# A change to a kernel

A Trainium2 kernel in raw Bass. Each change is traced through the code before it is run; then its result is given, and at the end why.

## The inputs

The reference program's inputs, by name, type and shape:

~~~text
x: float32 [128, 32, 256]
ctx_1024: float32 [128, 257, 256]
mask_1x1xSxS2_bk0: bool [1, 1, 32, 257]
L0_xattn_Wq: float32 [256, 256]
L0_xattn_bq: float32 [256]
L0_xattn_Wk: float32 [256, 256]
L0_xattn_bk: float32 [256]
L0_xattn_Wv: float32 [256, 256]
L0_xattn_bv: float32 [256]
L0_xattn_Wo: float32 [256, 256]
L0_xattn_bo: float32 [256]
L0_attn_W_in: float32 [256, 1024]
L0_attn_b_in: float32 [1024]
L0_attn_conv_w: float32 [512, 1, 4]
L0_attn_conv_b: float32 [512]
L0_attn_A: float32 [512, 16]
L0_attn_C: float32 [512, 16]
L0_attn_Dp: float32 [512]
L0_attn_W_out: float32 [512, 256]
L0_attn_b_out: float32 [256]
L0_ffn_gate_w: float32 [16, 256]
L0_ffn_e_bias: float32 [16]
L0_ffn_gate_proj: float32 [16, 128, 256]
L0_ffn_up_proj: float32 [16, 128, 256]
L0_ffn_down_proj: float32 [16, 256, 128]
L0_ffn_shared_gate_w: float32 [128, 256]
L0_ffn_shared_up_w: float32 [128, 256]
L0_ffn_shared_down_w: float32 [256, 128]
~~~

## The kernel

This version passes the check below. Parts that the changes do not touch are left out, as marked.

~~~python
import concourse.bass as bass
from concourse import mybir
from concourse.alu_op_type import AluOpType as ALU
from contextlib import ExitStack
F32 = mybir.dt.float32
F32R = mybir.dt.float32r
ACT = mybir.ActivationFunctionType
AX = mybir.AxisListType.X
P = 128
BATCH, SEQ, DM = 128, 32, 256
KEYS = 257
HEADS, DK = 16, 16
TOK = BATCH * SEQ
NT = TOK // P
CH = DM // P
BLK = 512
NB = TOK // BLK
TPB = BLK // P
BPB = BLK // SEQ
# ... lines 20 to 29 left out
PAIRS = BATCH // 2
PK = 2 * KEYS
WIN = 258
K_UNITS = tuple((lo, cols, o) for lo, cols in ((0, WIN), (WIN, PK - WIN)) for o in range(CH))
def wait(eng, sem, count):
    if isinstance(count, int) and count <= 0:
        return
    eng.wait_ge(sem, count)
# ... lines 38 to 52 left out
def split_matmul(nc, out, lhs, rhs, start, stop, **kw):
    nc.tensor.matmul(out, lhs[0], rhs[0], start=start, stop=False, **kw)
    nc.tensor.matmul(out, lhs[1], rhs[0], start=False, stop=False, **kw)
    return nc.tensor.matmul(out, lhs[0], rhs[1], start=False, stop=stop, **kw)
class Mem:
    def __init__(self, nc, ctx, tag):
        self.nc, self.ctx, self.tag = nc, ctx, tag
    def sb(self, name, shape, dt=F32):
        return self.ctx.enter_context(self.nc.sbuf_tensor(f"{self.tag}_{name}", shape, dt))
    def ps(self, name, shape=(P, 512)):
        return self.ctx.enter_context(self.nc.psum_tensor(f"{self.tag}_{name}", list(shape), F32))
    def sem(self, name):
        return self.ctx.enter_context(self.nc.semaphore(f"{self.tag}_{name}"))
def inverse_deviation(nc, m, c):
    ve, sd = m.sb("ve", [P, NT]), m.sb("sd", [P, NT])
    var_ready, sqrt_ready, rstd_ready = m.sem("var_ready"), m.sem("sqrt_ready"), m.sem("rstd_ready")
    def on_dve(dve):
        nc.vector.tensor_scalar(ve[:, :], c["mv"][:, :, 1], EPS, None, ALU.add).then_inc(var_ready, 1)
        dve.wait_ge(sqrt_ready, 1)
        nc.vector.reciprocal(c["rstd"][:, :], sd[:, :]).then_inc(rstd_ready, 1)
# ... lines 73 to 77 left out
class NormStage:
# ... lines 79 to 82 left out
    def normalise(self, dve, n):
        c = self.c
        wait(dve, self.tp_ready, n)
        for t in range(TPB):
            ti = n * TPB + t
            last = self.nc.vector.tensor_scalar(
                self.xn[:, t * DM:(t + 1) * DM], c["x_tok"][:, bass.ds(ti, 1), :].rearrange("p a d -> p (a d)"),
                c["mv"][:, bass.ds(ti, 1), 0], c["rstd"][:, bass.ds(ti, 1)], ALU.subtract, ALU.mult)
        last.then_inc(self.xn_ready, 1)
    def transposes(self, pe, n):
# ... lines 93 to 95 left out
        for ci in range(CH):
            for t in range(TPB):
                last = self.nc.tensor.transpose(self.tp[ci][:, t * P:(t + 1) * P],
                                                self.xn[:, t * DM + ci * P:t * DM + (ci + 1) * P],
# ... lines 100 to 106 left out
    def low(self, dve, n):
        for ci in range(CH):
            cols = bass.ds(n * BLK, BLK)
            dve.wait_ge(self.hi_ready, n * CH + ci + 1)
            self.nc.vector.tensor_tensor(self.xTl[:, ci, cols], self.tp[ci][:, :],
                                         self.xTh[:, ci, cols].bitcast(F32), ALU.subtract
# ... lines 113 to 115 left out
def set_up(nc, a, c):
    with ExitStack() as ctx:
        m = Mem(nc, ctx, "set")
        w_raw = m.sb("w_raw", [P, 3, CH, DM])
        mask_i = m.sb("mask_i", [P, KEYS], mybir.dt.int32)
        mask_f = m.sb("mask_f", [P, KEYS])
        keep = m.sb("keep", [P, 3])
        fours = m.sb("fours", [64, 16])
        stats = m.sb("stats", [P, NT, 6])
# ... lines 125 to 127 left out
        XT = NT // 4
# ... lines 129 to 137 left out
        def _(act):
# ... lines 139 to 142 left out
            act.dma_start(c["b_qk"][:, :, :], a["b_qk"]).then_inc(b_in, 16)
# ... lines 144 to 150 left out
        def _(pool):
# ... lines 152 to 161 left out
            for k, (tile, rows, n) in enumerate(((c["quarter"], SEQ, 4), (fours, 4, 16))):
# ... lines 163 to 173 left out
        def _(dve):
# ... lines 175 to 179 left out
            def mask():
                dve.wait_ge(mask_in, 16)
                ch.link(nc.vector.tensor_copy(mask_f[:, :], mask_i[:, :]))
                ch.link(nc.vector.tensor_scalar(c["mask_add"][:, :], mask_f[:, :], -NEG, NEG, ALU.mult, ALU.add))
                ch.link(nc.vector.reduce_sum(keep[:, 0:1], mask_f[:, :], AX))
                ch.link(nc.vector.reciprocal(keep[:, 1:2], keep[:, 0:1]))
                ch.link(nc.vector.tensor_scalar(keep[:, 2:3], keep[:, 1:2], 0.0, None, ALU.mult))
                ch.link(nc.vector.tensor_scalar(c["mask_add"][:, :], c["mask_add"][:, :], keep[:, 2:3], None, ALU.add))
                dve.wait_ge(made, 11)
                ch.link(nc.vector.tensor_reduce(c["query_of"][:, :],
                                                c["ident"][:, :].rearrange("p (k q) -> p q k", q=SEQ), AX, ALU.add))
# ... lines 191 to 202 left out
            dve.wait_ge(aggr, NT)
def queries(nc, a, c, xTh, xTl):
    with ExitStack() as ctx:
        m = Mem(nc, ctx, "q")
        qp = [m.ps(f"qp{i}") for i in range(2)]
        vp = m.ps("vp")
        rstd_dve, rstd_act = inverse_deviation(nc, m, c)
        norm = NormStage(nc, m, c, m.sb("xn", [P, TPB * DM]), [m.ps(f"tp{i}") for i in range(CH)], xTh, xTl)
        last_raw = m.sb("last_raw", [P, CH, BATCH])
        last_hi, last_lo = m.sb("last_hi", [P, CH, BATCH], F32R), m.sb("last_lo", [P, CH, BATCH], F32R)
        v_blk = m.sb("v_blk", [P, CH, PAIRS, 2, 2, 4])
        vw_sb = [m.sb(f"vw_sb{i}", [P, 2, DM]) for i in range(2)]
        wp = [m.ps(f"wp{i}") for i in range(2)]
        b_wide = m.sb("b_wide", [P, CH, P])
        S = {k: m.sem(k) for k in ("last_in", "ctx_in", "v_blk_ready", "last_hi_ready", "last_lo_ready", "v_ready",
                                   "wp_ready", "vw_ready", "vw_out0", "vw_out1", "b_wide_ready", "b_o_ready")}
# ... lines 219 to 221 left out
        def _(pe):
            norm.transposes(pe, 0)
            pe.wait_ge(S["last_lo_ready"], 1)
            for o in range(CH):
                for ci in range(CH):
                    split_matmul(nc, vp[:, o * P:(o + 1) * P], (c["wh"][:, 2, ci, o * P:(o + 1) * P],
# ... lines 228 to 230 left out
            for ci in range(CH):
                last = nc.tensor.matmul(vp[:, DM:], b_wide[:, ci, :], c["w_o"][:, ci, :], start=ci == 0,
                                        stop=ci == CH - 1)
            last.then_inc(S["v_ready"], 1)
            def block_of_queries(n):
                norm.ready(pe, n)
                cols = bass.ds(n * BLK, BLK)
                for o in range(CH):
                    wait(pe, biased_q, (n - 1) * CH + o + 1)
                    for ci in range(CH):
                        last = split_matmul(nc, qp[o][:, :], (c["wh"][:, 0, ci, o * P:(o + 1) * P],
                                                              c["wl"][:, 0, ci, o * P:(o + 1) * P]),
                                            (xTh[:, ci, cols], xTl[:, ci, cols]), ci == 0, ci == CH - 1)
                    last.then_inc(q_ready, 1)
            def values_out(i):
                pe.wait_ge(S["v_blk_ready"], CH * 2)
                wait(pe, S["vw_ready"], i - 1)
                for t in (2 * i, 2 * i + 1):
                    for o in range(CH):
                        last = nc.tensor.matmul(wp[i % 2][64 * o:64 * o + 64, (t % 2) * DM:(t % 2 + 1) * DM],
# ... lines 251 to 262 left out
        def _(act):
            def block_of_queries(n):
                for o in range(CH):
                    act.wait_ge(q_ready, n * CH + o + 1)
                    nc.scalar.activation(c["q"][:, o, bass.ds(n * BLK, BLK)], qp[o][:, :], ACT.Identity,
                                         bias=c["b_qk"][:, 0, o:o + 1]).then_inc(biased_q, 1)
# ... lines 269 to 284 left out
        def _(sp):
# ... lines 286 to 289 left out
            for i in range(NB):
                sp.wait_ge(S["vw_ready"], i + 1)
                for o in range(CH):
                    for h in range(2):
                        sp.dma_start(a["vw"].rearrange("(t h) (o r) n -> h o r t n", h=2, o=CH)[h, o, :, 2 * i:2 * i + 2, :],
# ... lines 295 to 298 left out
        def _(dve):
            rstd_dve(dve)
            norm.normalise(dve, 0)
            nc.vector.tensor_copy(b_wide[:, :, :], c["b_v"][:, :].unsqueeze(2).to_broadcast([P, CH, P])
# ... lines 303 to 311 left out
            for o in range(CH):
                for e in range(2):
                    heads = c["head_rows"][:, :].rearrange("p (i e) -> p e i", e=2)[:, e, :]
                    nc.vector.tensor_tensor(
                        v_blk[:, o, :, e, :, :],
                        vp[:, o * P:(o + 1) * P].rearrange("p (x b) -> p x b", b=2).unsqueeze(3).to_broadcast([P, PAIRS, 2, 4]),
                        heads.unsqueeze(1).unsqueeze(1).to_broadcast([P, PAIRS, 2, 4]), ALU.mult
                        ).then_inc(S["v_blk_ready"], 1)
            nc.vector.tensor_tensor(c["b_o"][:, :], vp[:, DM:], c["b_o"][:, :], ALU.add).then_inc(S["b_o_ready"], 1)
# ... lines 321 to 328 left out
        def _(pool):
            pool.wait_ge(S["b_o_ready"], 1)
            with pool.Fori(0, NB) as n:
                pool.wait_ge(norm.xn_ready, n + 1)
                xb = c["x_tok"][:, bass.ds(n * TPB, TPB), :]
                nc.gpsimd.tensor_tensor(xb, xb, c["b_o"][:, :].unsqueeze(1).to_broadcast([P, TPB, DM]), ALU.add
                                        ).then_inc(biased, 1)
            pool.wait_ge(biased, NB)
def attention(nc, a, c):
    with ExitStack() as ctx:
        m = Mem(nc, ctx, "at")
        ctx_raw = c["ctx_raw"]
        ctx_hi = [m.sb(f"ctx_hi{i}", [P, CH, PK], F32R) for i in range(2)]
# ... lines 342 to 349 stand in the diff
        inv = [m.sb(f"inv{i}", [P, 4]) for i in range(2)]
        q_now = [m.sb(f"q_now{i}", [P, CH, 2, SEQ]) for i in range(2)]
        pT = [m.sb(f"pT{i}", [P, 2, 512]) for i in range(2)]
        p_last = m.sb("p_last", [P, 4, 8])
        o_even = [m.sb(f"o_even{i}", [P, CH, SEQ]) for i in range(2)]
        oT = m.sb("oT", [P, CH, P])
# ... lines 356 to 365 stand in the diff
            "norm_ready", "t_ready", "t_last_ready", "pT0_ready", "pT1_ready",
            "av_ready", "oT_ready", "y_ready", "x_ready", "dve_chain")}
        block = ctx.enter_context(nc.Block())
        turn = [None]
        def arrived(eng, n, par):
            wait(eng, S[f"ctx_in{par}"], (n // 2 if isinstance(n, int) else turn[0] + 2 - par) * 16)
# ... lines 372 to 375 left out
        def load_vw(sp, t):
            wait(sp, S["y_ready"], t)
            for half in range(2):
                for o in range(CH):
                    sp.dma_start(vw[half * 32 + o * 16:half * 32 + o * 16 + 16, :],
                                 a["vw"][bass.ds(t, 1), o * 32 + half * 16:o * 32 + half * 16 + 16, :].rearrange(
                                     "a p n -> (a p) n")).then_inc(S["vw_in"], 16)
        @block.sync
        def _(sp):
            with sp.Fori(0, PAIRS // 2 - 1) as j:
                load(sp, sp.snap(j * 2 + 2), 0)
                load(sp, sp.snap(j * 2 + 3), 1)
                load_vw(sp, j)
            load_vw(sp, NT - 1)
        def pe_k(pe, n, par):
            pe.wait_ge(S["ctx_hi_ready"], n + 1)
# ... lines 392 to 425 stand in the diff
                pe.wait_ge(S["k123_ready"], n * 3 + 3)
                wait(pe, S["pT0_ready"], n * 2)
                wait(pe, S["pT1_ready"], n * 2)
            else:
                pe.wait_ge(S["masked"], n * 8 + 4)
            pe.wait_ge(S["q_ready"], n * 2 + b + 1)
            for o in range(CH):
                for i in range(4):
                    rows = slice(32 * i, 32 * i + 32)
                    q = q_now[b][rows, o, :, :].rearrange("p e q -> p (e q)")
                    last = nc.tensor.matmul(sc[i][64 * o:64 * o + 64, 0:KEYS], q,
                                            k[rows, o, b * KEYS:(b + 1) * KEYS], start=True, stop=True,
                                            tile_position=(32 * i, 64 * o))
# ... lines 439 to 445 stand in the diff
                    last = nc.tensor.transpose(sc[2 * b + kt][:, i * P:(i + 1) * P], prob[:, b, i, kt * P:(kt + 1) * P],
                                               c["ident"][:, :])
# ... lines 448 to 473 stand in the diff
            pe.wait_ge(S["p_blk_ready"], t * 2 + 2)
            last = nc.tensor.matmul(yb, p_blk[:, :], vw[:, :], start=False, stop=True)
# ... lines 476 to 493 stand in the diff
        def _(pe):
            pe_k(pe, 0, 0)
            pe_step(pe, 0, 0)
            pe_step(pe, 1, 1)
            with pe.Fori(0, PAIRS // 2 - 2) as j:
                turn[0] = j
                pe_step(pe, j * 2 + 2, 0)
# ... lines 501 to 516 stand in the diff
            wait(act, S["vp_ready"], n * 2 - 2)
            nc.scalar.activation(ctx_hi[par][:, :, :], ctx_raw[par][:, :, :], ACT.Copy
                                 ).then_inc(S["ctx_hi_ready"], 1)
        def act_exp(act, n, b, groups):
# ... lines 521 to 527 stand in the diff
            act.wait_ge(S["t_ready"], n * 4 + b * 2 + 1)
            wait(act, S["av_ready"], n * 2 + b - 1)
            nc.scalar.activation(pT[b][:, 0, :], sc[2 * b][:, :], ACT.Copy).then_inc(S["pT0_ready"], 1)
        def act_step(act, n, par, k_next=True):
            if k_next:
                act_ctx(act, n + 1, 1 - par)
# ... lines 534 to 540 left out
        def _(act):
# ... lines 542 to 545 left out
            with act.Fori(0, PAIRS // 2 - 2) as j:
                turn[0] = j
                act_step(act, j * 2 + 2, 0)
                act_step(act, j * 2 + 3, 1)
            act_step(act, PAIRS - 2, 0)
            act_step(act, PAIRS - 1, 1, False)
        def pool_ctx(pool, n, par):
            pool.wait_ge(S["ctx_hi_ready"], n + 1)
# ... lines 554 to 563 stand in the diff
            nc.gpsimd.tensor_tensor(q_now[b][:, :, :, :], q.unsqueeze(2).to_broadcast([P, CH, 2, SEQ]),
                                    c["odd_even"][:, :].unsqueeze(1).unsqueeze(3).to_broadcast([P, CH, 2, SEQ]),
                                    ALU.mult).then_inc(S["q_ready"], 1)
        def pool_step(pool, n, par, more=True):
            if more:
                pool_ctx(pool, n + 1, 1 - par)
            pool_norm(pool, n, 0)
            if more:
                for b in range(2):
                    pool_q(pool, n + 1, b)
            pool_norm(pool, n, 1)
        @block.gpsimd
# ... lines 576 to 581 stand in the diff
            pool_step(pool, 1, 1)
            with pool.Fori(0, PAIRS // 2 - 2) as j:
                pool_step(pool, j * 2 + 2, 0)
                pool_step(pool, j * 2 + 3, 1)
            pool_step(pool, PAIRS - 2, 0)
            pool_step(pool, PAIRS - 1, 1, False)
        def dve_k(dve, n):
# ... lines 589 to 603 stand in the diff
                    wait(dve, S["exp_ready"], n * 8 + b * 4 - 4)
                dve.wait_ge(S["s_ready"], n * 8 + i + 1)
                settle(nc, spot[0:1, i:i + 1])
                nc.vector.tensor_tensor_reduce(
# ... lines 608 to 623 stand in the diff
                                    c["quarter"][:, :].unsqueeze(2).to_broadcast([P, 4, 8]), ALU.mult
                                    ).then_inc(S["p_last_ready"], 1)
# ... lines 626 to 632 stand in the diff
                                    last_ps[rows, :].unsqueeze(1).to_broadcast([32, 2, SEQ]),
                                    c["batch_rows"][rows, :].unsqueeze(2).to_broadcast([32, 2, SEQ]), ALU.mult
# ... lines 635 to 641 stand in the diff
            q0 = (par * 2 + b) * SEQ
            nc.vector.scalar_tensor_tensor(out=oT[:, :, q0:q0 + SEQ], in0=o[:, :, 1, :], scalar=c["odd_even"][:, 1:2],
                                           in1=o_even[b][:, :, :], op0=ALU.mult, op1=ALU.add
                                           ).then_inc(S["oT_ready"], 1)
        def dve_x(dve, t):
            dve.wait_ge(S["y_ready"], t + 1)
            xt = c["x_tok"][:, bass.ds(t, 1), :].rearrange("p a d -> p (a d)")
            nc.vector.tensor_tensor(xt, yb, xt, ALU.add).then_inc(S["x_ready"], 1)
        def dve_stats(dve, ch, t, part):
            if part == 0:
                dve.wait_ge(S["x_ready"], t + 1)
# ... lines 653 to 655 left out
            elif part == 1:
# ... lines 657 to 659 left out
            else:
                ch.sync()
                ch.add(nc.vector.tensor_reduce(c["mv"][:, bass.ds(t, 1), :].rearrange("p a d -> p (a d)"),
                                               mv_tile[:, :].unsqueeze(2), AX, ALU.add))
        def dve_step(dve, ch, n, par, k_next=True):
            first = isinstance(n, int) and n == 0
# ... lines 666 to 682 stand in the diff
            if tile is not None:
                dve_x(dve, tile)
            dve_p_last(dve, n)
            dve_pT(dve, n, 0)
            dve_pT(dve, n, 1)
        @block.vector
        def _(dve):
# ... lines 690 to 693 left out
            first = ch.n
            with dve.Fori(0, PAIRS // 2 - 2) as j:
                per = 4 + 3
                ch.at(j * per + first)
                turn[0] = j
# ... lines 699 to 701 left out
            ch.at(first + per * (PAIRS // 2 - 2))
            dve_step(dve, ch, PAIRS - 2, 0)
            dve_step(dve, ch, PAIRS - 1, 1, False)
            for b in range(2):
                dve_o(dve, ch, PAIRS - 1, 1, b)
            dve_p_blk(dve, PAIRS - 1, 1)
            dve_x(dve, NT - 1)
            for part in range(3):
                dve_stats(dve, ch, NT - 1, part)
# ... lines 711 to 715 left out
WG, WD = 2 * CH * P, DM
def recurrent(nc, a, c, xTh, xTl):
    with ExitStack() as ctx:
        m = Mem(nc, ctx, "rec")
        xpad = [m.sb(f"xpad{i}", [P, BPB, SEQ + TAPS - 1]) for i in range(2)]
# ... lines 721 to 728 left out
        proj = [m.ps(f"proj{i}") for i in range(2)]
        up = m.ps("up", (NS, 512))
        yp = [m.ps(f"yp{i}") for i in range(2)]
        op = [m.ps(f"op{i}") for i in range(2)]
        S = {k: m.sem(k) for k in ("proj_ready", "x_part", "conv_start", "padded", "conv_step", "conv_ready",
                                   "up_ready", "u_ready", "sum_ready", "h_ready", "h_block_ready", "gate_ready",
                                   "sig_ready", "yp_ready",
                                   "dir_ready", "gated", "y_ready", "op_ready", "x_ready", "biased", "stat_step")}
# ... lines 737 to 744 left out
        def _(sp):
            for i in range(CH):
                sp.dma_start(w_raw[:, i, :], a["W_in"][i * P:(i + 1) * P, :]).then_inc(w_in[i], 16)
            for name, src in (("A", a["A"].rearrange("(c p) n -> p c n", p=P)), ("C_T", a["C_T"]),
                              ("w_out", a["W_out"].rearrange("(c p) n -> p c n", p=P)), ("cols", a["cols"]),
# ... lines 750 to 753 left out
        def _(pe):
            def product(bank, e, cols):
                for ci in range(CH):
                    last = split_matmul(nc, bank[:, :], (c["wih"][:, ci, e * P:(e + 1) * P],
                                                         c["wil"][:, ci, e * P:(e + 1) * P]),
                                        (xTh[:, ci, cols], xTl[:, ci, cols]), ci == 0, ci == CH - 1)
# ... lines 760 to 776 left out
            def gates(g, js):
                for j in js:
                    if isinstance(g, int) and g == 0 and j < 2:
# ... lines 780 to 789 left out
            def outputs(g, ts):
                pe.wait_ge(S["y_ready"], g * 2 + ts[0] // 2 + 1)
                for t in ts:
                    wait(pe, S["x_ready"], g * TPB + t - 1)
                    for j in range(ECH):
                        last = nc.tensor.matmul(op[t % 2][:, 0:DM], y[:, j, t * P:(t + 1) * P], c["w_out"][:, j, :],
# ... lines 796 to 820 left out
        def _(act):
            cv = c["cols"]
            def inputs(g, before=None, steps=None, more=True):
                cols = bass.ds(g * BLK, BLK)
                for j in range(ECH):
                    act.wait_ge(S["proj_ready"], g * ECH + j + 1)
                    wait(act, S["conv_ready"], g * ECH + j - 1)
                    nc.scalar.activation(xpad[j % 2][:, :, TAPS - 1:TAPS - 1 + SEQ],
                                         proj[j % 2][:, :].rearrange("p (b s) -> p b s", s=SEQ), ACT.Identity,
# ... lines 830 to 833 left out
                    nc.scalar.activation(conv[:, j, cols].rearrange("p (b s) -> p b s", s=SEQ), xpad[j % 2][:, :, 0:SEQ],
                                         ACT.Identity, bias=cv[:, 8 + j:9 + j],
# ... lines 836 to 847 left out
            def block_of_states(g, half):
                wait(act, S["yp_ready"], g * ECH)
                act.wait_ge(S["h_ready"], (half + 1) * SEQ)
                nc.scalar.activation(h_block[:, :], state[rows[half], bass.ds((g - half * HB) * BLK, BLK)], ACT.Copy
                                     ).then_inc(S["h_block_ready"], 1)
            def recur(half, base, i):
                s = base + i
                if isinstance(s, int) and s < 0:
                    return
                hs = state[rows[half], :].rearrange("n (b s) -> n b s", s=SEQ)
                if isinstance(s, int) and s == 0:
                    act.wait_ge(S["u_ready"], (half + 1) * HB)
                    nc.scalar.activation(hs[:, :, 0], hs[:, :, 0], ACT.Tanh).then_inc(S["h_ready"], 1)
                else:
                    act.wait_ge(S["sum_ready"], half * (SEQ - 1) + s)
# ... lines 863 to 892 left out
            for i in range(5):
                recur(0, SEQ - 5, i)
# ... lines 895 to 913 left out
        def _(pool):
            pool.memset(xpad[0][:, :, 0:TAPS - 1], 0.0).then_inc(S["padded"], 1)
            pool.memset(xpad[1][:, :, 0:TAPS - 1], 0.0).then_inc(S["padded"], 1)
            for half in range(HALF):
                hs = state[rows[half], :].rearrange("n (b s) -> n b s", s=SEQ)
                with pool.Fori(1, SEQ) as s:
                    pool.wait_ge(S["h_ready"], s + half * SEQ)
# ... lines 921 to 925 left out
        def _(dve):
            dve.wait_ge(S["padded"], 2)
            cv = c["cols"]
            def convolution(g, turned=True, normalised=True):
                for j in range(ECH):
# ... lines 931 to 935 left out
                    acc = conv[:, j, bass.ds(g * BLK, BLK)].rearrange("p (b s) -> p b s", s=SEQ)
                    for i in range(1, TAPS):
                        if i > 1:
                            dve.wait_ge(S["conv_step"], (g * ECH + j) * (TAPS - 2) + i - 1)
                        ins = nc.vector.scalar_tensor_tensor(
                            out=acc, in0=xpad[j % 2][:, :, i:i + SEQ],
                            scalar=cv[:, 12 + j * TAPS + i:13 + j * TAPS + i], in1=acc, op0=ALU.mult, op1=ALU.add)
                        ins.then_inc(S["conv_ready"] if i == TAPS - 1 else S["conv_step"], 1)
            def gated(g, js):
                for j in js:
                    part = conv[:, j, bass.ds(g * BLK, BLK)]
                    dve.wait_ge(S["yp_ready"], g * ECH + j + 1)
                    nc.vector.scalar_tensor_tensor(
                        out=part, in0=part, scalar=cv[:, 28 + j:29 + j],
                        in1=yp[j % 2][:, :], op0=ALU.mult, op1=ALU.add).then_inc(S["dir_ready"], 1)
                    dve.wait_ge(S["sig_ready"], g * ECH + j + 1)
                    dve.wait_ge(S["dir_ready"], g * ECH + j + 1)
                    nc.vector.tensor_tensor(part, proj[j % 2][:, :], part, ALU.mult).then_inc(S["gated"], 1)
            def outputs(g, ts):
                for t in ts:
# ... lines 956 to 960 left out
                    nc.vector.tensor_tensor(xt, op[t % 2][:, 0:DM], xt, ALU.add).then_inc(S["x_ready"], 1)
                    dve.wait_ge(S["x_ready"], ti + 1)
# ... lines 963 to 989 left out
            dve.wait_ge(S["stat_step"], NT * 3)
def routing(nc, a, c, xTh, xTl):
    with ExitStack() as ctx:
# ... lines 993 to 997 left out
        score, choice = m.sb("score", [P, NT, NE]), m.sb("choice", [P, NT, NE])
        beats = [m.sb(f"beats{i}", [P, NT, NE]) for i in range(3)]
        rank, grank = m.sb("rank", [P, NT, NE]), m.sb("grank", [P, NT, NG])
        wins, gwins = m.sb("wins", [P, NT, NE]), m.sb("gwins", [P, NT, NG])
        pair = [m.sb(f"pair{i}", [P, NT, NG]) for i in range(8)]
        norm = [m.sb(f"norm{i}", [P, NT]) for i in range(2)]
        weight = c["weight"][:, :, :]
        rstd_dve, rstd_act = inverse_deviation(nc, m, c)
        norm_block = NormStage(nc, m, c, m.sb("xn", [P, TPB * DM]), [m.ps(f"tp{i}") for i in range(CH)], xTh, xTl)
        lg = [m.ps(f"lg{i}") for i in range(2)]
        tk = m.ps("tk")
# ... lines 1009 to 1013 left out
        y_sb = m.sb("y_sb", [P, TPB * DM])
        gp, up, yp = [lg[0], m.ps("gp1")], [lg[1], m.ps("up1")], norm_block.tp
        S = {k: m.sem(k) for k in ("gw_in", "bias_in", "zeroed", "gw_ready", "lg_ready", "logT_ready", "tk_ready",
                                   "score_ready", "chain", "w_in", "w_ready", "g_ready", "u_ready", "act_ready", "up_ready",
                                   "h_ready", "h_hi_ready", "h_lo_ready", "y_ready", "y_read", "x_ready", "next_in")}
# ... lines 1019 to 1029 left out
        def add(pool, b):
            pool.wait_ge(S["y_read"], b + 1)
            xb = c["x_tok"][:, b * TPB:(b + 1) * TPB, :].rearrange("p t d -> p (t d)")
            pool.tensor_tensor(xb, xb, y_sb[:, :], ALU.add).then_inc(S["x_ready"], 1)
        @block.gpsimd
        def _(pool):
# ... lines 1036 to 1043 left out
            for b in range(NB):
# ... lines 1045 to 1047 left out
                pool.tensor_tensor(h[:, :], act_g[b % 2][:, :], up_sb[b % 2][:, :], ALU.mult).then_inc(S["h_ready"], 1)
# ... lines 1049 to 1054 left out
            pool.wait_ge(S["x_ready"], LATE)
        @block.tensor
        def _(pe):
            norm_block.transposes(pe, 0)
            pe.wait_ge(S["gw_ready"], 2)
            for n in range(NB):
# ... lines 1061 to 1064 left out
                for ci in range(CH):
                    cols = slice(n * BLK, (n + 1) * BLK)
                    last = split_matmul(nc, lg[n % 2][:, :], (gwh[:, ci, :], gwl[:, ci, :]),
                                        (xTh[:, ci, cols], xTl[:, ci, cols]), ci == 0, ci == CH - 1)
                last.then_inc(S["lg_ready"], 1)
            pe.wait_ge(S["logT_ready"], NB)
            for t in range(NT):
# ... lines 1072 to 1074 left out
            def down(b):
# ... lines 1076 to 1079 left out
                for t in range(TPB):
                    hs = slice(t * P, (t + 1) * P)
                    last = split_matmul(nc, yp[t // 2][:, t % 2 * DM:(t % 2 + 1) * DM], (h_hi[:, hs], h_lo[:, hs]),
# ... lines 1083 to 1085 left out
            def gate_and_up(b):
                cols = slice(b * BLK, (b + 1) * BLK)
                for kind, bank, done, read in ((0, gp, "g_ready", "act_ready"), (1, up, "u_ready", "up_ready")):
                    wait(pe, S[read], b - 1)
                    for ci in range(CH):
                        w0 = (kind * CH + ci) * P
                        last = split_matmul(nc, bank[b % 2][:, :], (w_hi[:, w0:w0 + P], w_lo[:, w0:w0 + P]),
                                            (xTh[:, ci, cols], xTl[:, ci, cols]), ci == 0, ci == CH - 1)
# ... lines 1094 to 1101 left out
        def _(act):
# ... lines 1103 to 1113 left out
            def read_out(b):
                act.wait_ge(S["y_ready"], b + 1)
                wait(act, S["x_ready"], b)
# ... lines 1117 to 1135 left out
        def _(dve):
# ... lines 1137 to 1158 left out
            ch.link(tt(choice[:, :, :], score[:, :, :], e_bias[:, :].unsqueeze(1).to_broadcast([P, NT, NE]), ALU.add))
# ... lines 1160 to 1190 left out
            ch.link(tt(choice[:, :, :].rearrange("p t (g i) -> p (t g) i", i=PG),
                       choice[:, :, :].rearrange("p t (g i) -> p (t g) i", i=PG),
                       pair[1][:, :, :].rearrange("p t g -> p (t g)").unsqueeze(2).to_broadcast([P, NT * NG, PG]),
                       ALU.mult))
            ranks(choice, rank, wins, NE)
            ch.link(nc.vector.tensor_scalar(beats[0][:, :, :], rank[:, :, :], 4.0, None, ALU.is_lt))
            ch.link(tt(weight, score[:, :, :], beats[0][:, :, :], ALU.mult))
            ch.link(nc.vector.reduce_sum(norm[0][:, :], weight, AX))
            ch.link(nc.vector.tensor_scalar(norm[0][:, :], norm[0][:, :], 1e-20, None, ALU.add))
            ch.link(nc.vector.reciprocal(norm[1][:, :], norm[0][:, :]))
            ch.link(tt(weight, weight, norm[1][:, :].unsqueeze(2).to_broadcast([P, NT, NE]), ALU.mult))
            ch.link(nc.vector.tensor_scalar(weight, weight, 2.5, None, ALU.mult))
# ... lines 1203 to 1209 left out
def experts(nc, a, c, xTh, xTl, out):
    with ExitStack() as ctx:
# ... lines 1212 to 1219 left out
        gp = [m.ps(f"gp{i}") for i in range(2)]
        up = [m.ps(f"up{i}") for i in range(2)]
        yp = m.ps("yp", (P, TPB, DM))
        S = {k: m.sem(k) for k in ("w_in0", "w_in1", "w_hi_ready", "w_lo_ready", "g_ready", "u_ready",
                                   "act_ready", "h_ready", "h_hi_ready", "h_lo_ready",
                                   "y_ready", "x_ready", "stored")}
        block = ctx.enter_context(nc.Block())
        def over_experts(eng, first, other, end):
            def expert(e, par):
                first(e, par)
# ... lines 1230 to 1242 left out
        def _(sp):
            def load(e, par):
                if not isinstance(e, int):
# ... lines 1246 to 1252 left out
            for b in range(NB):
                sp.wait_ge(S["x_ready"], of(NE - 1, b) + 1)
# ... lines 1255 to 1258 left out
        def _(pe):
            def up_products(e, b, par, bpar):
# ... lines 1261 to 1263 left out
                cols = bass.ds(b * BLK, BLK)
                for kind, bank, done in ((0, gp[bpar], "g_ready"), (1, up[bpar], "u_ready")):
                    for ci in range(CH):
                        w0 = (kind * CH + ci) * P
                        last = split_matmul(nc, bank[:, :], (w_hi[par][:, w0:w0 + P], w_lo[par][:, w0:w0 + P]),
                                            (xTh[:, ci, cols], xTl[:, ci, cols]), ci == 0, ci == CH - 1)
                    last.then_inc(S[done], 1)
            def down_product(i, par, bpar):
                pe.wait_ge(S["h_hi_ready"], i + 1)
                pe.wait_ge(S["h_lo_ready"], i + 1)
                wait(pe, S["x_ready"], i)
                for t in range(TPB):
                    hs = slice(t * P, (t + 1) * P)
                    last = split_matmul(nc, yp[:, t, :], (h_hi[bpar][:, hs], h_lo[bpar][:, hs]),
                                        (w_hi[par][:, WG:WG + WD], w_lo[par][:, WG:WG + WD]), True, True)
                last.then_inc(S["y_ready"], 1)
            def first(e, par):
                pe.wait_ge(S["w_lo_ready"], e + 1)
                up_products(e, 0, par, 0)
                if not (isinstance(e, int) and e == 0):
# ... lines 1284 to 1287 left out
            over_experts(pe, first, other, lambda: down_product(NE * NB - 1, 1, 1))
        @block.scalar
        def _(act):
# ... lines 1291 to 1301 left out
            def pair_of(e):
                return e // 2 if isinstance(e, int) else half[0]
# ... lines 1304 to 1330 left out
        def _(dve):
# ... lines 1332 to 1336 left out
            def hidden(i, bpar):
# ... lines 1338 to 1340 left out
                nc.vector.tensor_tensor(h[bpar][:, :], act_g[:, :], up[bpar][:, :], ALU.mult).then_inc(S["h_ready"], 1)
            def add(e, i, b):
                dve.wait_ge(S["y_ready"], i + 1)
                for t in range(TPB):
                    ti = b * TPB + t
                    xt = c["x_tok"][:, bass.ds(ti, 1), :].rearrange("p a d -> p (a d)")
                    last = nc.vector.scalar_tensor_tensor(
                        out=xt, in0=yp[:, t, :],
                        scalar=c["weight"][:, bass.ds(ti, 1), bass.ds(e, 1)].rearrange("p a b -> p (a b)"), in1=xt,
                        op0=ALU.mult, op1=ALU.add)
                last.then_inc(S["x_ready"], 1)
# ... lines 1352 to 1410 left out
def kernel(**inputs):
# ... lines 1412 to 1448 left out
    a["vw"] = nc.dram_tensor("vw", (NT, 64, DM), F32, kind="Internal").ap()
# ... lines 1450 to 1453 left out
~~~

## The check

Each version is built for the chip and then run in the instruction-level simulator with its race detector on. The run must end, and the outputs must be finite and agree with the reference within bounds. A version can fail by a data race, a semaphore race, a deadlock, NaN or inf, wrong values, a read of memory that it has not written, or a refusal by the build. The simulator fills memory that was never written with NaN and refuses most reads of bytes that still belong to an earlier tile. The race detector takes semaphore waits and drains, with what follows from them, as order. Queue order serves between TensorE's matmuls and transposes, except in the row-tile case below; on another engine it does not order a compute instruction's write after an earlier compute instruction's read, whatever the distance. It also counts as data races, when nothing orders them, two engines on one PSUM bank and 32-partition quadrant, reads included; two matmuls from different row tiles of one tiling mode into one bank and quadrant; and two Pool instructions in which different Q7 cores both read or both write the same 16 partitions, the cores being counted from each operand's start partition. A wait on an engine's compute instruction covers its earlier compute instructions. Most reads of SBUF or PSUM bytes last written under another tensor's name are refused, padding included.

## Change 1, to the kernel above

~~~diff
--- before.py
+++ after.py
@@ -342,8 +342,8 @@
         ctx_lo = [m.sb(f"ctx_lo{i}", [P, CH, PK], F32R) for i in range(2)]
         k = m.sb("k", [P, CH, PK])
         v_sb = [m.sb(f"v_sb{i}", [P, 2, 2, DM]) for i in range(2)]
-        vw = m.sb("vw", [64, DM])
-        p_blk = m.sb("p_blk", [64, P])
+        vw = m.sb("vw", [P, DM])
+        p_blk = m.sb("p_blk", [P, P])
         prob = m.sb("prob", [P, 2, 4, KEYS])
         least = [m.sb(f"least{i}", [P, 4]) for i in range(2)]
         total = [m.sb(f"total{i}", [P, 4]) for i in range(2)]
@@ -356,10 +356,11 @@
         spot = m.sb("spot", [1, 10])
         stats, mv_tile = m.sb("stats", [P, 6]), m.sb("mv_tile", [P, 2])
         sc = [m.ps(f"sc{i}") for i in range(4)]
-        pj = [m.ps(f"pj{i}") for i in range(2)]
-        ob = [m.ps(f"ob{i}") for i in range(2)]
-        yb = pj[0][:, 0:DM]
-        last_ps = pj[1][0:64, 0:SEQ]
+        pj = [m.ps(f"pj{i}") for i in range(3)]
+        k_bank = (2, 0, 1, 2)
+        ob = m.ps("ob")
+        yb = ob[:, DM:2 * DM]
+        last_ps = ob[0:64, DM:DM + SEQ]
         S = {s: m.sem(s) for s in (
             "ctx_in0", "ctx_in1", "ctx_hi_ready", "ctx_lo_ready", "vw_in", "p_zero", "p_last_ready", "p_blk_ready",
             "q_ready", "kp_ready", "k0_ready", "k123_ready", "vp_ready", "v0_ready", "v1_ready", "s_ready", "masked", "exp_ready", "inv_ready",
@@ -392,34 +393,30 @@
             pe.wait_ge(S["ctx_lo_ready"], n + 1)
             for u, (lo, cols, o) in enumerate(K_UNITS):
                 if u == 0:
+                    wait(pe, S["k123_ready"], n * 3)
+                elif u == 1:
                     wait(pe, S["v0_ready"], n)
-                elif u == 1:
+                elif u == 2:
                     wait(pe, S["v1_ready"], n)
-                elif u == 2:
+                else:
                     pe.wait_ge(S["k0_ready"], n + 1)
-                else:
-                    pe.wait_ge(S["k123_ready"], n * 3 + 1)
                 for ci in range(CH):
-                    last = split_matmul(nc, pj[u % 2][:, 0:cols],
+                    last = split_matmul(nc, pj[k_bank[u]][:, 0:cols],
                                         (c["wh"][:, 1, ci, o * P:(o + 1) * P], c["wl"][:, 1, ci, o * P:(o + 1) * P]),
                                         (ctx_hi[par][:, ci, lo:lo + cols], ctx_lo[par][:, ci, lo:lo + cols]),
                                         ci == 0, ci == CH - 1)
                 last.then_inc(S["kp_ready"], 1)
-        def pe_v(pe, n, par, b):
-            if b == 0:
-                pe.wait_ge(S["k123_ready"], n * 3 + 2)
-                x_done = (n - 1) // 2 if isinstance(n, int) else turn[0] + par
-                wait(pe, S["x_ready"], x_done)
-            else:
-                pe.wait_ge(S["k123_ready"], n * 3 + 3)
-                wait(pe, S["p_blk_ready"], n)
-            for kt in range(2):
+        def pe_v(pe, n, par, b, kts):
+            if kts[0] == 0:
+                pe.wait_ge(S["k123_ready"], n * 3 + 1 + b)
+            for kt in kts:
                 lo = b * KEYS + kt * P
                 for ci in range(CH):
                     last = split_matmul(nc, pj[b][:, kt * DM:(kt + 1) * DM],
                                         (ctx_hi[par][:, ci, lo:lo + P], ctx_lo[par][:, ci, lo:lo + P]),
                                         (c["wh"][:, 2, ci, :], c["wl"][:, 2, ci, :]), ci == 0, ci == CH - 1)
-            last.then_inc(S["vp_ready"], 1)
+            if kts[-1] == 1:
+                last.then_inc(S["vp_ready"], 1)
         def pe_scores(pe, n, b):
             if b == 0:
                 pe.wait_ge(S["k0_ready"], n + 1)
@@ -439,7 +436,7 @@
                     if o == CH - 1:
                         last.then_inc(S["s_ready"], 1)
         def pe_transposes(pe, n, b):
-            pe.wait_ge(S["norm_ready"], n * 2 + b + 1)
+            pe.wait_ge(S["norm_ready"], n * 4 + b * 2 + 2)
             pe.wait_ge(S["masked"], n * 8 + 6 + 2 * b)
             for kt in range(2):
                 for i in range(4):
@@ -448,26 +445,27 @@
                 last.then_inc(S["t_ready"], 1)
         def pe_last(pe, n, par):
             pe.wait_ge(S["p_last_ready"], n + 1)
+            wait(pe, S["oT_ready"], n * 2)
+            wait(pe, S["x_ready"], n // 2 if isinstance(n, int) else turn[0] + par_next[0])
             nc.tensor.matmul(last_ps[32 * par:32 * par + 32, :], p_last[:, :, :].rearrange("p a b -> p (a b)"),
                              c["query_of"][:, :], start=True, stop=True, tile_position=(0, 32 * par)
                              ).then_inc(S["t_last_ready"], 1)
+        par_next = [0]
         def pe_av(pe, n, par, b):
             pe.wait_ge(S["pT0_ready"], n * 2 + b + 1)
             pe.wait_ge(S["pT1_ready"], n * 2 + b + 1)
             pe.wait_ge(S[f"v{b}_ready"], n + 1)
-            wait(pe, S["oT_ready"], n * 2 + b - 1)
             for g in range(CH):
                 for kt in range(2):
                     for j in range(4):
                         hd = slice(g * P + 32 * j, g * P + 32 * j + 32)
                         q0 = j * P + g * 64
-                        last = nc.tensor.matmul(ob[b][32 * j:32 * j + 32, g * 64:(g + 1) * 64], v_sb[par][:, b, kt, hd],
+                        last = nc.tensor.matmul(ob[32 * j:32 * j + 32, b * P + g * 64:b * P + (g + 1) * 64], v_sb[par][:, b, kt, hd],
                                                 pT[b][:, kt, q0:q0 + 64], start=kt == 0, stop=kt == 1,
                                                 tile_position=(0, 32 * j))
             last.then_inc(S["av_ready"], 1)
-        def pe_out(pe, t, last_k):
+        def pe_out(pe, t):
             pe.wait_ge(S["oT_ready"], t * 4 + 4)
-            pe.wait_ge(S["k123_ready"], last_k)
             for ci in range(CH):
                 nc.tensor.matmul(yb, oT[:, ci, :], c["w_o"][:, ci, :], start=ci == 0, stop=False)
             pe.wait_ge(S["vw_in"], t * 64 + 64)
@@ -476,18 +474,20 @@
             last.then_inc(S["y_ready"], 1)
         def pe_step(pe, n, par):
             first, final = isinstance(n, int) and n == 0, isinstance(n, int) and n == PAIRS - 1
-            pe_v(pe, n, par, 0)
+            par_next[0] = par
+            pe_v(pe, n, par, 0, (0, 1))
             pe_scores(pe, n, 0)
             if not first:
+                pe_last(pe, n - 1, 1 - par)
                 for b in range(2):
                     pe_av(pe, n - 1, 1 - par, b)
-                pe_last(pe, n - 1, 1 - par)
+            pe_v(pe, n, par, 1, (0,))
             pe_scores(pe, n, 1)
-            pe_v(pe, n, par, 1)
+            pe_v(pe, n, par, 1, (1,))
             if not final:
                 pe_k(pe, n + 1, 1 - par)
             if not first and par == 0:
-                pe_out(pe, n // 2 - 1 if isinstance(n, int) else turn[0], n * 3 + 5)
+                pe_out(pe, n // 2 - 1 if isinstance(n, int) else turn[0])
             pe_transposes(pe, n, 0)
             pe_transposes(pe, n, 1)
         @block.tensor
@@ -501,16 +501,16 @@
                 pe_step(pe, j * 2 + 3, 1)
             pe_step(pe, PAIRS - 2, 0)
             pe_step(pe, PAIRS - 1, 1)
+            pe_last(pe, PAIRS - 1, 1)
             for b in range(2):
                 pe_av(pe, PAIRS - 1, 1, b)
-            pe_last(pe, PAIRS - 1, 1)
-            pe_out(pe, NT - 1, PAIRS * 3)
+            pe_out(pe, NT - 1)
         def act_k(act, n, us):
             for u in us:
                 lo, cols, o = K_UNITS[u]
                 act.wait_ge(S["kp_ready"], n * 4 + u + 1)
                 wait(act, S["s_ready"], n * 8)
-                nc.scalar.activation(k[:, o, lo:lo + cols], pj[u % 2][:, 0:cols], ACT.Identity,
+                nc.scalar.activation(k[:, o, lo:lo + cols], pj[k_bank[u]][:, 0:cols], ACT.Identity,
                                      bias=c["b_qk"][:, 1, o:o + 1]).then_inc(S["k123_ready"], 1)
         def act_ctx(act, n, par):
             arrived(act, n, par)
@@ -521,7 +521,7 @@
             for g in groups:
                 act.wait_ge(S["masked"], n * 8 + b * 4 + g + 1)
                 if g == 0:
-                    wait(act, S["inv_ready"], n * 2 + b - 1)
+                    wait(act, S["inv_ready"], n * 4 + b * 2 - 2)
                 nc.scalar.activation(prob[:, b, g, :], prob[:, b, g, :], ACT.Exp, bias=least[b][:, g:g + 1],
                                      scale=-1.0, accum_out=total[b][:, g:g + 1]).then_inc(S["exp_ready"], 1)
         def act_pT(act, n, b):
@@ -554,10 +554,11 @@
             nc.gpsimd.tensor_tensor(ctx_lo[par][:, :, :], ctx_raw[par][:, :, :], ctx_hi[par][:, :, :].bitcast(F32),
                                     ALU.subtract).then_inc(S["ctx_lo_ready"], 1)
         def pool_norm(pool, n, b):
-            pool.wait_ge(S["inv_ready"], n * 2 + b + 1)
-            nc.gpsimd.tensor_tensor(prob[:, b, :, :], prob[:, b, :, :],
-                                    inv[b][:, :].unsqueeze(2).to_broadcast([P, 4, KEYS]), ALU.mult
-                                    ).then_inc(S["norm_ready"], 1)
+            for h in range(2):
+                pool.wait_ge(S["inv_ready"], n * 4 + b * 2 + h + 1)
+                nc.gpsimd.tensor_tensor(prob[:, b, 2 * h:2 * h + 2, :], prob[:, b, 2 * h:2 * h + 2, :],
+                                        inv[b][:, 2 * h:2 * h + 2].unsqueeze(2).to_broadcast([P, 2, KEYS]), ALU.mult
+                                        ).then_inc(S["norm_ready"], 1)
         def pool_q(pool, n, b):
             wait(pool, S["s_ready"], n * 8 - 4 + b * 4)
             q = c["q"][:, :, bass.ds((n * 2 + b) * SEQ, SEQ)]
@@ -576,6 +577,9 @@
         def _(pool):
             pool_ctx(pool, 0, 0)
             pool.memset(p_blk[:, :], 0.0).then_inc(S["p_zero"], 1)
+            pool.wait_ge(S["p_zero"], 1)
+            pool.memset(vw[64:, :], 0.0).then_inc(S["p_zero"], 1)
+            pool.wait_ge(S["p_zero"], 2)
             for b in range(2):
                 pool_q(pool, 0, b)
             pool_step(pool, 0, 0)
@@ -589,15 +593,15 @@
             lo, cols, o = K_UNITS[0]
             dve.wait_ge(S["kp_ready"], n * 4 + 1)
             wait(dve, S["s_ready"], n * 8)
-            nc.vector.tensor_scalar(k[:, o, lo:lo + cols], pj[0][:, 0:cols], c["b_qk"][:, 1, o:o + 1], None, ALU.add
+            nc.vector.tensor_scalar(k[:, o, lo:lo + cols], pj[k_bank[0]][:, 0:cols], c["b_qk"][:, 1, o:o + 1], None, ALU.add
                                     ).then_inc(S["k0_ready"], 1)
         def dve_v(dve, n, par, b):
             dve.wait_ge(S["vp_ready"], n * 2 + b + 1)
             wait(dve, S["av_ready"], n * 2 - 3 + b)
             nc.vector.tensor_copy(v_sb[par][:, b, :, :], pj[b][:, :].rearrange("p (k n) -> p k n", k=2)
                                   ).then_inc(S[f"v{b}_ready"], 1)
-        def dve_mask_max(dve, n, b):
-            for g in range(4):
+        def dve_mask_max(dve, n, b, groups):
+            for g in groups:
                 i = b * 4 + g
                 if g == 0:
                     wait(dve, S["t_ready"], n * 4 - 2 + 2 * b)
@@ -608,16 +612,16 @@
                     out=prob[:, b, g, :], in0=sc[g][:, 0:KEYS], in1=c["mask_add"][:, :],
                     scale=-SCALE, scalar=-NEG, op0=ALU.add, op1=ALU.min, accum_out=least[b][:, g:g + 1]
                 ).then_inc(S["masked"], 1)
-        def dve_inv(dve, n, b):
-            dve.wait_ge(S["exp_ready"], n * 8 + b * 4 + 4)
-            wait(dve, S["norm_ready"], n * 2 + b - 1)
-            nc.vector.reciprocal(inv[b][:, :], total[b][:, :]).then_inc(S["inv_ready"], 1)
+        def dve_inv(dve, n, b, h):
+            dve.wait_ge(S["exp_ready"], n * 8 + b * 4 + 2 * h + 2)
+            wait(dve, S["norm_ready"], n * 4 + b * 2 + h - 3)
+            nc.vector.reciprocal(inv[b][:, 2 * h:2 * h + 2], total[b][:, 2 * h:2 * h + 2]).then_inc(S["inv_ready"], 1)
         def dve_pT(dve, n, b):
             dve.wait_ge(S["t_ready"], n * 4 + b * 2 + 2)
             wait(dve, S["av_ready"], n * 2 + b - 1)
             nc.vector.tensor_copy(pT[b][:, 1, :], sc[2 * b + 1][:, :]).then_inc(S["pT1_ready"], 1)
         def dve_p_last(dve, n):
-            dve.wait_ge(S["norm_ready"], n * 2 + 2)
+            dve.wait_ge(S["norm_ready"], n * 4 + 4)
             wait(dve, S["t_last_ready"], n)
             nc.vector.tensor_tensor(p_last[:, :, :],
                                     prob[:, :, :, KEYS - 1].rearrange("p b g -> p (b g)").unsqueeze(1).to_broadcast([P, 4, 8]),
@@ -626,7 +630,7 @@
         def dve_p_blk(dve, n, par):
             dve.wait_ge(S["t_last_ready"], n + 1)
             if par == 0:
-                dve.wait_ge(S["p_zero"], 1)
+                dve.wait_ge(S["p_zero"], 2)
                 wait(dve, S["y_ready"], n // 2 if isinstance(n, int) else turn[0] + 1)
             rows = slice(32 * par, 32 * par + 32)
             nc.vector.tensor_tensor(p_blk[rows, 64 * par:64 * par + 64].rearrange("p (b q) -> p b q", b=2),
@@ -635,7 +639,7 @@
                                     ).then_inc(S["p_blk_ready"], 1)
         def dve_o(dve, ch, n, par, b):
             dve.wait_ge(S["av_ready"], n * 2 + b + 1)
-            o = ob[b][:, 0:P].rearrange("p (g e q) -> p g e q", g=CH, e=2)
+            o = ob[:, b * P:(b + 1) * P].rearrange("p (g e q) -> p g e q", g=CH, e=2)
             ch.link(nc.vector.tensor_scalar(o_even[b][:, :, :], o[:, :, 0, :], c["odd_even"][:, 0:1], None, ALU.mult))
             if b == 0 and par == 0:
                 wait(dve, S["y_ready"], n // 2 if isinstance(n, int) else turn[0] + 1)
@@ -666,17 +670,21 @@
             tile = None if first or par == 1 else n // 2 - 1 if isinstance(n, int) else turn[0]
             before = None if isinstance(n, int) and n < 3 or par == 0 else (n - 3) // 2 if isinstance(n, int) else turn[0]
             dve_v(dve, n, par, 0)
-            dve_mask_max(dve, n, 0)
+            dve_mask_max(dve, n, 0, (0, 1, 2, 3))
+            dve_inv(dve, n, 0, 0)
             if not first:
-                for b in range(2):
-                    dve_o(dve, ch, n - 1, 1 - par, b)
-                dve_p_blk(dve, n - 1, 1 - par)
-            dve_inv(dve, n, 0)
-            dve_mask_max(dve, n, 1)
+                dve_o(dve, ch, n - 1, 1 - par, 0)
+            dve_inv(dve, n, 0, 1)
+            dve_mask_max(dve, n, 1, (0, 1, 2))
             dve_v(dve, n, par, 1)
+            dve_mask_max(dve, n, 1, (3,))
+            dve_inv(dve, n, 1, 0)
             if k_next:
                 dve_k(dve, n + 1)
-            dve_inv(dve, n, 1)
+            dve_inv(dve, n, 1, 1)
+            if not first:
+                dve_o(dve, ch, n - 1, 1 - par, 1)
+                dve_p_blk(dve, n - 1, 1 - par)
             if before is not None:
                 for part in range(3):
                     dve_stats(dve, ch, before, part)
~~~

### Trace

1. The diff, in order.
- `vw` and `p_blk` grow from 64 to 128 rows.
- PSUM: `pj` goes from 2 tensors to 3 and `ob` from two to one. `yb` becomes `ob[:, 256:512]`, and `last_ps` becomes `ob[0:64, 256:288]`. `k_bank = (2, 0, 1, 2)` is new.
- `pe_k`: new banks and waits (`k123_ready`, `v0_ready`, `v1_ready`, `k0_ready`).
- `pe_v`: a `kts` argument, and the `x_ready` and `p_blk_ready` waits leave.
- `pe_transposes`: `norm_ready` count, now four per pair.
- `pe_last`: waits on `oT_ready` and `x_ready` added.
- `pe_av`: its `oT_ready` wait goes, and its output moves to columns `b * P + ...` of `ob`.
- `pe_out`: the `k123_ready` wait goes.
- `pe_step` and the epilogue are reordered.
- `act_k`, `act_exp`: bank and `inv_ready` count. `pool_norm`, `dve_inv`: halves.
- Pool zeroes `vw[64:]`, and `p_zero` counts to 2.
- DVE: `dve_k` bank, `dve_mask_max` groups, `dve_p_last` and `dve_p_blk` counts, `dve_o` columns, a new order in `dve_step`.

2. `vw` and `p_blk`. The final matmul `nc.tensor.matmul(yb, p_blk[:, :], vw[:, :], ...)` now contracts over 128 rows. Rows 64..127 of `p_blk` are zeroed by the full memset and those of `vw` by `pool.memset(vw[64:, :], 0.0)`. The loads write `vw` rows 0..63 only. `dve_p_blk` with `par == 0` waits `p_zero` 2, and PE waits `p_blk_ready` before that matmul, so both fills are ordered. Operands are 128x128 and 128x256, and the output takes 256 fp32 columns, which is legal.

3. PSUM space. `sc` has 4 banks, `pj` 3 and `ob` 1, so 8 of 8. The total is unchanged.

4. K banks. Does any unit overwrite one not yet read out? Unit 0 of pair n (bank 2) waits `k123_ready` 3n, so the previous pair's unit 3 has been read. Unit 1 (bank 0) waits `v0_ready` n, and unit 2 (bank 1) waits `v1_ready` n. Unit 3 waits `k0_ready` n+1, so unit 0 has been read. `pe_v` b=0 waits `k123_ready` 3n+1 and b=1 waits 3n+2, which cover units 1 and 2. For n=0 the counts are 0, 0, 0, 1, then 1 and 2. These close.

5. Split `pe_v` b=1. The kt=0 group ends before kt=1 begins, in other columns of `pj[1]`. The Trainium skill's PSUM page says that a second `first_mm` clears bits and not data, so the finished group keeps its values. `vp_ready` rises only after kt=1, so DVE reads late enough.

6. Halved normalisation. `inv_ready` and `norm_ready` both reach 4 per pair. `pool_norm` (n, b, h) waits 4n+2b+h+1, the matching reciprocal. `dve_inv` waits `norm_ready` 4n+2b+h-3: for n=1, b=0, h=0 that is 1, the previous pair's same half. `act_exp` waits `inv_ready` 4n+2b-2: for n=1, b=0 that is 2, both halves of pair 0, b=0. `pe_transposes` waits 4n+2b+2. All agree.

7. Deadlock? In step n, PE runs V0, scores 0, last, AV 0, AV 1, half of V1, scores 1, the other half of V1, K, out, transposes. DVE in the same step asks for V0, scores 0, AV 0, scores 1, V1, K unit 0, AV 1, and `y_ready` last. Scores 1 need `masked` 8n+4, which DVE produces before `dve_o` b=0. `pe_out` needs `oT_ready` 2n and `p_blk_ready`, both before `dve_x` on DVE. `pe_last` in loop step 2j+2 waits `x_ready` j and in 2j+3 waits j+1. `dve_x(j)` runs in DVE step 2j+2, so both can be met. No cycle appears in the printed lines. The ACT order inside `act_step` is left out.

8. The shared bank `ob`, at `pe_last`. `pe_last(n-1)` waits `p_last_ready` n. `dve_p_last(n-1)` stands after the previous step's `dve_o`, `dve_p_blk` and `dve_x`, so the wait covers those reads. On entry the bank is free.

9. AV against `dve_o`. Could DVE read `ob` columns 0..127 while PE writes columns 128..255? In the epilogue, pair 63, PE runs `for b in range(2): pe_av(pe, PAIRS - 1, 1, b)`. The first call raises `av_ready` to 127. The second waits `pT0_ready` 128, `pT1_ready` 128 and `v1_ready` 64, none of which depends on `dve_o(63, 0)`. The removed line `wait(pe, S["oT_ready"], n * 2 + b - 1)` would give 126 here, so even it would not hold this pair apart. The separate banks did that before.

10. The DVE side: `dve_o(..., 63, 1, 0)` waits `av_ready` 127 and then reads `ob[:, 0:128]` twice, for `o_even` and for `oT`. Count 127 is met by AV b=0 alone. Nothing DVE did earlier (`dve_pT` waits `t_ready` and an older `av_ready`) depends on AV b=1. So the read of all four quadrants of the bank and PE's write of other columns in all four quadrants are unordered either way. The PSUM page of the Trainium skill says a collision is by bank and quadrant, disjoint columns included. This is a race under the check.

11. The same pair in the middle, n=10: `dve_o(9, 0)` waits `av_ready` 19, and `pe_av(9, 1)` brings 20. Before it DVE waited `vp_ready` 21, `s_ready` up to 84 and `exp_ready` 82. The first two come from PE instructions ahead of AV. The third passes through ACT, whose order is partly omitted. The epilogue needs no such line.

12. `pe_out` against `dve_p_blk`. In step n=2, `pe_out(0)` waits `oT_ready` 4, then writes `yb`, columns 256..511 of `ob`, with `start=ci == 0`. DVE runs `dve_o(1, 1)`, which makes `oT_ready` 4, and only then `dve_p_blk(1, 1)`, which reads `last_ps` at columns 256..287, rows 32..63. PE waits `p_blk_ready` 2 only before its third matmul. So the first two matmuls can overwrite the last-key row while DVE reads it. The old code kept `last_ps` in `pj[1]` and `yb` in `pj[0]`. This is a second race, on the same bytes.

13. `dve_x` against later writers: `pe_last` waits `x_ready` before it writes over `yb`. That one closes.

14. Weighing. Waits, counts, space and zero fills hold. Two orders on bank `ob` are missing: AV b=1 against the read of AV b=0, and the output projection against the read of `last_ps`. Both follow from printed waits on any schedule. The second could also spoil values, but an unordered pair is reported as a race first. The forecast is a data race on the merged PSUM bank.

Verdict before the run: it fails with a data race (chance of passing: 3 in 100).

### Result

The version failed with a data race.

~~~text
PsumBankConflict: PSUM bank conflict (core 0): DVE READ(at_ob) and the earlier PE WRITE(at_ob) both use PSUM bank 7, partitions 0-31, and nothing orders them: the earlier instruction is PE instruction #360 and engine DVE is only synchronized with PE instructions through #347.
Prior Instruction I-971 :  PE Matmult out=[dt.float32@at_ob_set+192:[[512, 32], [1, 64]]] in=[dt.float32@at_pT1_set+576:[[1024, 128], [1, 64]], dt.float32@at_v_sb0_set+896:[[1024, 128], [1, 32]]] start_tensor_calc=False stop_tensor_calc=True tile_size=(128, 32) tile_position=(0, 0) 
Current Instruction I-2279 : DVE TensorScalarPtr wait:S[at_av_ready]>=1 out=[dt.float32@at_o_even0_set:[[64, 128], [1, 64]]] in=[dt.float32@at_ob_set:[[512, 128], [64, 2], [1, 32]], dt.float32@c_odd_even_set:[[2, 128], [1, 1]]] op0=AluOpType.mult reverse0=False op1=AluOpType.bypass reverse1=False apply_transpose=False is_tensor_scalar_addr=False is_scalar_tensor_tensor=False is_tensor_tensor_scan=False negate_second_output=False  update:S[at_dve_chain]++1
~~~

## Trying a fix

Steps 9 and 10 found this: PE #360 (I-971) writes `at_ob` columns 192..255 in pair 0's AV b=1, while DVE I-2279, `dve_o` b=0, waits only `at_av_ready` 1 and is synchronized through #347. Step 12's unordered `last_ps` read on that bank is mended too.

~~~diff
--- before.py
+++ after.py
@@ -467,8 +467,8 @@
         def pe_out(pe, t):
             pe.wait_ge(S["oT_ready"], t * 4 + 4)
+            pe.wait_ge(S["p_blk_ready"], t * 2 + 2)
             for ci in range(CH):
                 nc.tensor.matmul(yb, oT[:, ci, :], c["w_o"][:, ci, :], start=ci == 0, stop=False)
             pe.wait_ge(S["vw_in"], t * 64 + 64)
-            pe.wait_ge(S["p_blk_ready"], t * 2 + 2)
             last = nc.tensor.matmul(yb, p_blk[:, :], vw[:, :], start=False, stop=True)
             last.then_inc(S["y_ready"], 1)
@@ -639,5 +639,5 @@
                                     ).then_inc(S["p_blk_ready"], 1)
         def dve_o(dve, ch, n, par, b):
-            dve.wait_ge(S["av_ready"], n * 2 + b + 1)
+            dve.wait_ge(S["av_ready"], n * 2 + 2)
             o = ob[:, b * P:(b + 1) * P].rearrange("p (g e q) -> p g e q", g=CH, e=2)
             ch.link(nc.vector.tensor_scalar(o_even[b][:, :, :], o[:, :, 0, :], c["odd_even"][:, 0:1], None, ALU.mult))
~~~

Both `dve_o` reads now follow both AV halves, and `pe_out` starts after `dve_p_blk` has read `last_ps`. AV b=1 needs only `pT` and `v1_ready` from the previous DVE step, and `dve_p_blk` needs nothing from `pe_out` of its own step, so neither wait should close a cycle. `p_last_ready` guards the next `pe_last`. The main risk left is a deadlock through the left-out part of `act_step`, which the first fault may have hidden. Chance of passing: 85 in 100.

The patched version passed the check.

The pass confirms that the two hunks together order the accesses to `ob` and that no deadlock appears; neither hunk was tested alone, and the patched version was not run on a chip. It cures the fault. It gives up the overlap of `dve_o` b=0 with AV b=1, and of two `pe_out` matmuls with `dve_p_blk`. The forecast's "`pT` and `v1_ready` from the previous DVE step" is inexact: ACT raises `pT0_ready`. Its deadlock risk guessed at left-out lines.

## Why change 1 failed

The deciding rule is in the Trainium skill's PSUM page, and the check applies it too: a TensorE write and a VectorE access in one bank and quadrant collide even at disjoint columns. Before the change, `ob[0]` and `ob[1]` were separate banks, which protected the same wait. The page reports error 1004 and mostly wrong data in colliding reads, so a chip would be harmed whenever the two overlap in time (not run).

The trace in hindsight. Steps 9 and 10 decided it and hold, with the epilogue (127 against 128); the message names the same pair of accesses at pair 0, count 1. Step 11 left the route through ACT open because lines are omitted; for pair 0 the message settles it. Step 12's second fault, `pe_out` writing `yb` over `last_ps` before `dve_p_blk` reads it, is not named by the message, and no run had it alone. The patched version does not have it: `pe.wait_ge(S["p_blk_ready"], t * 2 + 2)` now stands before the first matmul. Step 7 rested partly on left-out ACT lines, and its "`y_ready` last" is not exact: after `dve_x`, `dve_pT` still waits `t_ready`, which PE raises after `pe_out`, so no cycle comes from it.

To carry over. When two PSUM tensors are merged into one bank, recheck every access, read or write, against those of the other engines to that bank and quadrant, disjoint columns included: a count that covered the reader's own half may no longer be enough.
